# A change to a kernel

A Trainium2 kernel in raw Bass. Each change is traced through the code before it is run; then its result is given, and at the end why.

## The kernel

This version passes the check below. Parts that the changes do not touch are left out, as marked.

~~~python
from collections import namedtuple
from contextlib import ExitStack, contextmanager
import numpy as np
import concourse.bass as bass
import concourse.mybir as mybir
F32 = mybir.dt.float32
F32R = mybir.dt.float32r
BF16 = mybir.dt.bfloat16
I32 = mybir.dt.int32
U8 = mybir.dt.uint8
ALU = mybir.AluOpType
ACT = mybir.ActivationFunctionType
# ... lines 13 to 129 left out
def attention(nc, st, name, heads, hd, cross, w, bias=None, plus_one=False, mask=None, mask_dram=None,
# ... lines 131 to 172 left out
        for i, (kind, part) in enumerate(parts):
# ... lines 174 to 177 left out
    with ExitStack() as ctx:
# ... lines 179 to 213 left out
        sems = ["xcur_ready", "ctx_ready", "kern_ready", "side_ready", "side_copied0", "side_copied1", "q_rotated", "k_rotated", "rope_step",
                "q_spread", "scores_ready", "masked_ready", "max_ready", "exp_done", "probs_turned", "probsT_ready", "values_done",
                "rsum_ready", "rinv_ready", "o_ready", "mask_loaded", "mask_ready", "bd_loaded", "first_tap", "tap_done", "sm_ready",
                "pool_tap", "rows_dve", "summed", "x_summed", "bias_added"]
        with turns_of(nc, B // per_turn) as turn, stage_sems(nc, sems + NORM_SEMS, looped=B > per_turn) as s, nc.Block(no_gpsimd_drain=True) as block:
# ... lines 219 to 246 left out
            def _(sp):
                for j in range(per_turn):
# ... lines 249 to 253 left out
                    if bd is not None:
                        if j >= 2:
                            sp.wait_ge(s.masked_ready, (j - 1) * groups)
# ... lines 257 to 325 left out
            def _(pe):
# ... lines 327 to 365 left out
                def scores(n):
# ... lines 367 to 378 left out
                    if again >= 0:
                        if masked:
                            pe.wait_ge(s.masked_ready, again + 1)
# ... lines 382 to 497 left out
            def _(dve):
# ... lines 499 to 542 left out
                def maxima(n):
# ... lines 544 to 549 left out
                    if masked:
# ... lines 551 to 563 left out
                        dve.tensor_tensor(s_sb[:, n % 2], rows, m, ALU.add).then_inc(s.masked_ready, 1)
                        dve.wait_ge(s.masked_ready, n + 1)
# ... lines 566 to 608 left out
def quad_attention(nc, st, name, w, bias=None, plus_one=False, rope=None, mask_dram=None):
# ... lines 610 to 617 left out
    with ExitStack() as ctx:
# ... lines 619 to 642 left out
        sems = ["vals_set", "probs_set", "shift_set", "x_biased",
# ... lines 644 to 647 left out
                "k_stored0", "k_stored1", "q_stored0", "q_stored1", "k_loaded0", "k_loaded1", "k_loaded2", "q_loaded0", "q_loaded1", "q_loaded2", "mask_loaded0", "mask_loaded1", "mask_ready", "masked_ready"]
        with stage_sems(nc, sems + NORM_SEMS) as s, nc.Block(no_gpsimd_drain=True) as block:
# ... lines 650 to 832 left out
            def _(pe):
# ... lines 834 to 874 left out
                def scores(h):
# ... lines 876 to 889 left out
                    if h >= 2:
                        pe.wait_ge(s.exp_done if mask_dram is None else s.masked_ready, h - 1)
# ... lines 892 to 955 left out
            def _(act):
# ... lines 957 to 977 left out
                def exponentials(h):
                    n, a = divmod(h, 2)
                    act.wait_ge(s.max_ready if mask_dram is None else s.masked_ready, h + 1)
# ... lines 981 to 1014 left out
            def _(dve):
# ... lines 1016 to 1078 left out
                def maxima(h):
                    n, a = divmod(h, 2)
                    dve.wait_ge(s.scores_ready, h + 1)
                    if mask_dram is not None:
# ... lines 1083 to 1089 left out
                        for i in range(2):
# ... lines 1091 to 1093 left out
                            if i == 1:
                                last.then_inc(s.masked_ready, 1)
# ... lines 1096 to 1130 left out
                    if h < halves:
                        maxima(h)
                    if i == 0 and j > 0:
                        inverses(j - 1)
                    if i == 3 and j > 0:
                        outputs(j - 1)
                    if i == 6 and j > 0:
                        normalise_vector(dve, norm, s, j - 1)
                    for x in items[h][1]:
                        copy_out(x)
                    if 0 <= h - 1 < halves:
                        copy_turned(h - 1)
                    for x in items[h][2]:
                        copy_out(x)
def self_heads(nc, st, name, w, bias=None, mask=None, conv=None, xT=None, inner=None, between=None):
    H, HD = 16, 16
    G = PER_QUAD
    T_BANK, O_BANK, SIDE = 4, 6, 7
    HALF = B // 2
    AHEAD, STAGED = 2, 4
    xT = st.XT if xT is None else xT
    with ExitStack() as ctx:
        def sb(n, shape, dt=F32):
            return ctx.enter_context(nc.sbuf_tensor(f"{name}_{n}", shape, dt))
        norm = all_batches(nc, ctx, st, f"{name}_heads")
        q_pad = sb("q_pad", [P, 2, KT, B, S])
        kT = sb("kT", [P, KT, B, S])
        vals = sb("vals", [S, 2, KT * G, 2 * 2, HD])
        s_sb = sb("s_sb", [S, 3, G, S])
        probs = sb("probs", [S, 3, G, S])
        probsT = sb("probsT", [S, 2, G, G * S])
        nmax = sb("nmax", [S, 3, G])
        rsum, rinv = sb("rsum", [S, B, H]), sb("rinv", [S, B, H])
        rinv_wide = sb("rinv_wide", [S, 2, D])
        r_sb, o_norm = sb("r_sb", [P, 2, KT * S]), sb("o_norm", [P, 2, KT * S])
        if inner:
            norm.xnew = norm.resid
        staged = sb("staged", [S, STAGED, H // 2, REL]) if between else None
        bd = sb("bd", [S, 2, H, S]) if between else None
        kept = sb("kept", [S, 3, G, S + 2]) if conv else None
        taps = sb("taps", [S, 2, H * 3 * TAP_PITCH]) if conv else None
        sems = ["vals_set", "kept_set", "x_biased", "q_ready", "q_even_copied", "q_odd_copied", "k_ready", "k_copied", "v_ready", "v_copied",
                "scores_ready", "masked_ready", "exp_done", "turned", "even_copied", "odd_copied", "values_done",
                "inv_ready", "inv_widened", "inv_spread", "inv_copied", "o_ready", "y_added",
                "kept_ready", "conv_ready", "taps_loaded0", "taps_loaded1", "x_summed",
                "bd_ready", "bd_first_copied", "bd_second_copied", "bd_stored0", "bd_stored1", "bd_stored2", "bd_stored3", "bd_loaded0", "bd_loaded1"]
        with stage_sems(nc, sems + NORM_SEMS) as s, nc.Block(no_gpsimd_drain=True) as block:
            x_b = lambda j: st.X[:, j, :]
            head = lambda r, n: 8 * (n // 2) + 2 * r + n % 2
            score_bank = lambda r: st.ps[0:S, r, 0:G * S].rearrange("q (n k) -> q n k", n=G)
            turned_tile = lambda g: st.ps[0:S, T_BANK + g % 2, 0:G * S]
            o_tile = st.ps[:, O_BANK, 0:KT * S]
            side = st.ps[:, SIDE]
            side_order = []
            for j in range(B + 2):
                side_order += [("y", j - 2, 0)] if j >= 2 else []
                side_order += [("inv", j - 1, 0)] if 1 <= j <= B else []
                side_order += [("v", j + 1, 0)] if j + 1 < B else []
                side_order += [("k", 1, j)] if j < KT else []
                side_order += [("turn_x", j - 2, 0)] if j >= 2 else []
            order = slice(None, None, -1) if conv else slice(None)
            def front_bank(kind, half, part):
                if kind == "k" and half > 0 or kind == "v" and half > 0:
                    return SIDE
                return {"k": 4, "q": 6, "v": 0}[kind] + part if half == 0 else 4 + part
            before = dict(zip(side_order[1:], side_order[:-1]))
            def wait_side(pe, x):
                if x not in before:
                    pe.wait_ge(s.q_even_copied, KT)
                    pe.wait_ge(s.q_odd_copied, KT)
                    return
                kind, j, part = before[x]
                if kind == "k":
                    pe.wait_ge(s.k_copied, KT * j + part + 1)
                elif kind == "v":
                    pe.wait_ge(s.v_copied, j + 1)
                elif kind == "inv":
                    pe.wait_ge(s.inv_copied, j + 1)
                elif kind == "y":
                    pe.wait_ge(s.y_added, j + 1)
# ... lines 1211 to 1217 stand in the diff
                unit = part // 2
                if unit >= STAGED:
                    eng.wait_ge(bd_stored[unit % STAGED], 16 * (unit // STAGED))
            def load(sp, j):
                for unit in (2 * j, 2 * j + 1):
                    sp.wait_ge(bd_stored[unit % STAGED], 16 * (unit // STAGED + 1))
                if j >= 2:
                    sp.wait_ge(s.masked_ready, G * (j - 1))
                sp.dma_start(bd[:, j % 2], between.skewed(j)).then_inc(bd_loaded[j % 2], 16)
            if between:
                @block.sync
                def _(sp):
                    def store(j):
                        for unit in (2 * j, 2 * j + 1):
                            sp.wait_ge(s.bd_first_copied, 2 * unit + 2)
                            sp.wait_ge(s.bd_second_copied, 2 * unit + 2)
                            sp.dma_start(between.rows(j)[:, (unit % 2) * (H // 2):(unit % 2 + 1) * (H // 2), :], staged[:, unit % STAGED]).then_inc(bd_stored[unit % STAGED], 16)
                    for j in range(AHEAD):
                        store(j)
                    for j in range(AHEAD):
                        load(sp, j)
                    for j in range(AHEAD, B):
                        store(j)
                        load(sp, j)
            if conv:
                @block.sync
                def _(sp):
                    for j in range(B):
                        if j >= 2:
                            sp.wait_ge(s.conv_ready, G * (j - 1))
                        sp.dma_start(taps[:, j % 2, :], conv.windows(j)).then_inc((s.taps_loaded0, s.taps_loaded1)[j % 2], 16)
            @block.gpsimd
            def _(pool):
                if conv:
                    pool.memset(kept[:], 0.0).then_inc(s.kept_set, 1)
                pool.memset(vals[:], 0.0).then_inc(s.vals_set, 1)
                if bias is not None:
                    for j in range(B):
                        pool.tensor_tensor(norm.resid[:, j, :], x_b(j), bias, ALU.add).then_inc(s.x_biased, 1)
                for j in range(B):
                    pool.wait_ge(s.inv_ready, j + 1)
                    if j >= 2:
                        pool.wait_ge(s.inv_spread, j - 1)
                    pool.tensor_copy(rinv_wide[:, j % 2, :].rearrange("q (h d) -> q h d", d=HD),
                                     rinv[:, j, :].unsqueeze(2).to_broadcast([S, H, HD])).then_inc(s.inv_widened, 1)
                    rstd_pool(pool, norm, s, j)
                    if inner:
                        pool.tensor_tensor(x_b(j), norm.resid[:, j, :], x_b(j), ALU.add).then_inc(s.x_summed, 1)
                        if j == B - 1:
                            pool.wait_ge(s.x_summed, j + 1)
            @block.tensor
            def _(pe):
                def project(kind, j, part):
                    bank = front_bank(kind, j, part)
                    if kind in ("q", "k"):
                        for k in range(KT):
                            last = pe.matmul(st.ps[:, bank, 0:HALF * S], (w.q if kind == "q" else w.k)[:, k, part * P:(part + 1) * P],
                                             xT[:, k, j * HALF:(j + 1) * HALF, :], start=(k == 0), stop=(k == KT - 1))
                        last.then_inc(s.q_ready if kind == "q" else s.k_ready, 1)
                    else:
                        for k in range(KT):
                            last = pe.matmul(st.ps[0:S, bank, 0:D], xT[:, k, j, :], w.v[:, k, :], start=(k == 0), stop=(k == KT - 1))
                        last.then_inc(s.v_ready, 1)
                def on_the_side(kind, j, part=0):
                    wait_side(pe, (kind, j, part))
                    if kind in ("k", "v"):
                        project(kind, j, part)
                    elif kind == "inv":
                        pe.wait_ge(s.inv_widened, j + 1)
                        for m in range(KT):
                            last = pe.matmul(side[:, m * S:(m + 1) * S], rinv_wide[:, j % 2, m * P:(m + 1) * P], st.ident[0:S, 0:S], start=True, stop=True)
                        last.then_inc(s.inv_spread, 1)
                    elif kind == "y":
                        pe.wait_ge(s.o_ready, j + 1)
                        for m in range(KT):
                            last = pe.matmul(side[0:S, 0:D], o_norm[:, j % 2, m * S:(m + 1) * S], w.o[:, m, :], start=(m == 0), stop=(m == KT - 1))
                        last.then_inc(s.y_ready, 1)
                    else:
                        pe.wait_ge(s.xnew_ready, j + 1)
                        for k in range(KT):
                            last = pe.transpose(side[:, k * S:(k + 1) * S], norm.xnew[:, j, k * P:(k + 1) * P], st.ident[0:S, 0:S])
                        last.then_inc(s.xnew_turned, 1)
                def positions(part):
                    j, q = divmod(part, 4)
                    m = q // 2
                    if part % (4 * HALF) == 0:
# ... lines 1304 to 1312 stand in the diff
                    for par in range(2):
                        for i in range(2):
                            r = 2 * (q % 2) + i
                            group = slice(SLOT * r, SLOT * (r + 1))
                            last = pe.matmul(st.ps[0:S, bd_bank(part) + i, par * REL:(par + 1) * REL], q_pad[group, par, m, j, :], between.pT[group, m, :],
                                             start=True, stop=True, tile_position=(SLOT * r, 0))
                    last.then_inc(s.bd_ready, 1)
                def scores(j):
                    if between:
                        pe.wait_ge(s.bd_first_copied, min(4 * (j + AHEAD), 4 * B))
                        pe.wait_ge(s.bd_second_copied, min(4 * (j + AHEAD), 4 * B))
                    if j == 0:
                        pe.wait_ge(s.v_copied, 1)
                    if j % HALF == 0:
                        pe.wait_ge(s.k_copied, KT * (j // HALF + 1))
                        pe.wait_ge(s.q_even_copied, KT * (j // HALF + 1))
                        pe.wait_ge(s.q_odd_copied, KT * (j // HALF + 1))
                    if j > 0:
                        pe.wait_ge(s.masked_ready, G * j)
                    for n in range(G):
                        m, par = divmod(n, 2)
                        for r in range(G):
                            group = slice(SLOT * r, SLOT * (r + 1))
                            last = pe.matmul(score_bank(r)[:, n, :], q_pad[group, par, m, j, :], kT[group, m, j, :], start=True, stop=True,
                                             tile_position=(SLOT * r, 0))
                    last.then_inc(s.scores_ready, 1)
                def convolve(g):
                    j, r = divmod(g, G)
                    if r == 0:
                        pe.wait_ge((s.taps_loaded0, s.taps_loaded1)[j % 2], 16 * (j // 2 + 1))
                    pe.wait_ge(s.kept_ready, g + 1)
                    for n in range(G):
                        for c in range(3):
                            first = ((G * r + n) * 3 + c) * TAP_PITCH
                            last = pe.matmul(score_bank(r)[:, n, :], taps[:, j % 2, first:first + S], kept[:, g % 3, n, c:c + S],
                                             start=(c == 0), stop=(c == 2))
                    last.then_inc(s.conv_ready, 1)
                def turn(g):
                    pe.wait_ge(s.exp_done, g + 1)
                    if g < 2:
                        pe.wait_ge(s.q_even_copied, 2 * KT)
                        pe.wait_ge(s.q_odd_copied, 2 * KT)
                    else:
                        pe.wait_ge((s.even_copied, s.odd_copied)[g % 2], g // 2)
                    for n in range(G):
                        last = pe.transpose(turned_tile(g)[:, n * S:(n + 1) * S], probs[:, g % 3, n, :], st.ident[0:S, 0:S])
                    last.then_inc(s.turned, 1)
                def values(j):
                    pe.wait_ge(s.even_copied, 2 * j + 2)
                    pe.wait_ge(s.odd_copied, 2 * j + 2)
                    pe.wait_ge(s.v_copied, j + 1)
                    if j > 0:
                        pe.wait_ge(s.o_ready, j)
                    for n in range(G):
                        m, par = divmod(n, 2)
                        for r in range(G):
                            last = pe.matmul(st.ps[SLOT * r:SLOT * (r + 1), O_BANK, m * S:(m + 1) * S],
                                             vals[:, j % 2, m * G + r, 2 * par:2 * par + 2, :], probsT[:, j % 2, r, n * S:(n + 1) * S],
                                             start=(par == 0), stop=(par == 1), tile_position=(0, SLOT * r))
                    last.then_inc(s.values_done, 1)
                for part in range(KT):
                    project("k", 0, part)
                for part in range(KT):
                    project("q", 0, part)
                if between:
                    pe.wait_ge(s.k_copied, KT)
                    for part in range(4 * AHEAD):
                        positions(part)
                    pe.wait_ge(s.bd_first_copied, 4 * AHEAD)
                    pe.wait_ge(s.bd_second_copied, 4 * AHEAD)
                project("v", 0, 0)
                for j in range(B + 2):
                    if j == 0 or conv and j < B:
                        scores(j)
                    if j == 0:
                        for part in range(KT):
                            project("q", 1, part)
                    if 1 <= j <= B:
                        turn(G * j - 2)
                    if j >= 2:
                        on_the_side("y", j - 2)
                    if conv and j < B:
                        convolve(G * j)
                    if 1 <= j <= B:
                        turn(G * j - 1)
                    if conv and j < B:
                        convolve(G * j + 1)
                    if 1 <= j <= B:
                        values(j - 1)
                    more = between and j + AHEAD < B
                    if more:
                        positions(4 * (j + AHEAD))
                    if 1 <= j <= B:
                        on_the_side("inv", j - 1)
                    if more:
                        positions(4 * (j + AHEAD) + 1)
                    if j < B:
                        if conv:
                            convolve(G * j + 2)
                        turn(G * j)
                    if more:
                        positions(4 * (j + AHEAD) + 2)
                    if j + 1 < B:
                        on_the_side("v", j + 1)
                    if j < KT:
                        on_the_side("k", 1, j)
                    if more:
                        positions(4 * (j + AHEAD) + 3)
                    if not conv and j + 1 < B:
                        scores(j + 1)
                    if j < B:
                        if conv:
                            convolve(G * j + 3)
                        turn(G * j + 1)
                    if j >= 2:
                        on_the_side("turn_x", j - 2)
            @block.scalar
            def _(act):
                def copy_q(j):
                    act.wait_ge(s.q_ready, KT * j + 2)
                    ps = st.ps[:, front_bank("q", j, 1), 0:HALF * S].rearrange("p (b t) -> p b t", t=S)
                    for par in range(2):
                        act.activation(q_pad[:, par, 1, j * HALF:(j + 1) * HALF, order], ps, ACT.Copy, scale=st.minus_quarter16[:, par:par + 1]).then_inc(s.q_odd_copied, 1)
                def copy_out(kind, j, part=0):
                    if kind == "k":
                        act.wait_ge(s.k_ready, KT * j + part + 1)
                        act.activation(kT[:, part, j * HALF:(j + 1) * HALF, :].rearrange("p b t -> p (b t)"),
                                       st.ps[:, front_bank("k", j, part), 0:HALF * S], ACT.Copy).then_inc(s.k_copied, 1)
                    elif kind == "inv":
                        act.wait_ge(s.inv_spread, j + 1)
                        act.activation(r_sb[:, j % 2, :], side[:, 0:KT * S], ACT.Copy).then_inc(s.inv_copied, 1)
                    else:
                        act.wait_ge(s.xnew_turned, j + 1)
                        act.activation(inner.turned[:, :, j, :] if inner else st.XT[:, :, j, :], side[:, 0:KT * S].rearrange("p (k t) -> p k t", k=KT), ACT.Copy).then_inc(s.x_stored, 1)
                def copy_positions(part):
                    act.wait_ge(s.bd_ready, part + 1)
                    wait_staged(act, part)
                    act.activation(staged_tile(part, 1), bd_tile(part, 1), ACT.Copy).then_inc(s.bd_second_copied, 1)
                def exponentials(g):
                    j, r = divmod(g, G)
                    act.wait_ge(s.masked_ready, g + 1)
                    if g >= 3:
                        act.wait_ge(s.turned, g - 2)
                    for n in range(G):
                        hd = head(r, n)
                        last = act.activation(probs[:, g % 3, n, :], s_sb[:, g % 3, n, :], ACT.Exp, scale=-1.0, bias=nmax[:, g % 3, n:n + 1],
                                              accum_out=rsum[:, j, hd:hd + 1])
                    last.then_inc(s.exp_done, 1)
                def copy_turned(g):
                    j, r = divmod(g, G)
                    act.wait_ge(s.turned, g + 1)
                    if j >= 2:
                        act.wait_ge(s.values_done, j - 1)
                    act.activation(probsT[:, j % 2, r, :], turned_tile(g), ACT.Copy).then_inc(s.odd_copied, 1)
                for part in range(KT):
                    copy_out("k", 0, part)
                copy_q(0)
                if between:
                    for part in range(4 * AHEAD):
                        copy_positions(part)
                for j in range(B + 2):
                    if conv and 1 <= j <= B:
                        exponentials(G * j - 1)
                    if not conv and j < B:
                        exponentials(G * j)
                    if 1 <= j <= B:
                        copy_turned(G * j - 1)
                    if j < B:
                        if conv:
                            exponentials(G * j)
                        else:
                            exponentials(G * j + 1)
                    if 1 <= j <= B:
                        copy_out("inv", j - 1)
                    more = between and j + AHEAD < B
                    if more:
                        copy_positions(4 * (j + AHEAD))
                    if j == 0:
                        copy_q(1)
                    if j < B:
                        exponentials(G * j + (1 if conv else 2))
                    if more:
                        copy_positions(4 * (j + AHEAD) + 1)
                        copy_positions(4 * (j + AHEAD) + 2)
                    if j < KT:
                        copy_out("k", 1, j)
                    if j < B:
                        exponentials(G * j + (2 if conv else 3))
                    if more:
                        copy_positions(4 * (j + AHEAD) + 3)
                    if j < B:
                        copy_turned(G * j + 1)
                    if j >= 2:
                        copy_out("turn_x", j - 2)
            @block.vector
            def _(dve):
                def copy_q(j):
                    dve.wait_ge(s.q_ready, KT * j + 1)
                    ps = st.ps[:, front_bank("q", j, 0), 0:HALF * S].rearrange("p (b t) -> p b t", t=S)
                    for par in range(2):
                        dve.tensor_scalar(q_pad[:, par, 0, j * HALF:(j + 1) * HALF, order], ps, st.minus_quarter16[:, par:par + 1], None, ALU.mult).then_inc(s.q_even_copied, 1)
                def copy_positions(part):
                    dve.wait_ge(s.bd_ready, part + 1)
                    wait_staged(dve, part)
                    dve.tensor_copy(staged_tile(part, 0), bd_tile(part, 0)).then_inc(s.bd_first_copied, 1)
                def copy_values(j):
                    dve.wait_ge(s.v_ready, j + 1)
                    if j == 0:
                        dve.wait_ge(s.vals_set, 1)
                    if j >= 2:
                        dve.wait_ge(s.values_done, j - 1)
                    heads = lambda t: t.rearrange("k (g c d) -> k g c d", c=2, d=HD)
                    dve.tensor_copy(vals[:, j % 2, :, 0:4:3, :], heads(st.ps[0:S, front_bank("v", j, 0), 0:D])).then_inc(s.v_copied, 1)
                def keep(g):
                    j, r = divmod(g, G)
                    dve.wait_ge(s.scores_ready, j + 1)
                    if g == 0:
                        dve.wait_ge(s.kept_set, 1)
                    if g >= 3:
                        dve.wait_ge(s.conv_ready, g - 2)
                    dve.tensor_tensor(kept[:, g % 3, :, 1:S + 1], score_bank(r), conv.keep.unsqueeze(1).to_broadcast([S, G, S]), ALU.mult).then_inc(s.kept_ready, 1)
                def maxima(g):
                    j, r = divmod(g, G)
                    if conv:
                        dve.wait_ge(s.conv_ready, g + 1)
                    else:
                        dve.wait_ge(s.scores_ready, j + 1)
                    if g >= 3:
                        dve.wait_ge(s.exp_done, g - 2)
                    if between and r == 0:
                        dve.wait_ge(bd_loaded[j % 2], 16 * (j // 2 + 1))
                    for n in range(G):
                        if between:
                            add = bd[:, j % 2, head(r, n), :]
                        else:
                            add = conv.mask if conv else mask
                        last = dve.tensor_tensor_reduce(s_sb[:, g % 3, n, :], score_bank(r)[:, n, :], add, 1.0, -3 * MASKED,
                                                        ALU.add, ALU.min, nmax[:, g % 3, n:n + 1])
                    last.then_inc(s.masked_ready, 1)
                def copy_turned(g):
                    j, r = divmod(g, G)
                    dve.wait_ge(s.turned, g + 1)
                    if j >= 2:
                        dve.wait_ge(s.values_done, j - 1)
                    dve.tensor_copy(probsT[:, j % 2, r, :], turned_tile(g)).then_inc(s.even_copied, 1)
                def inverses(j):
                    dve.wait_ge(s.exp_done, G * (j + 1))
                    dve.reciprocal(rinv[:, j, :], rsum[:, j, :]).then_inc(s.inv_ready, 1)
                def outputs(j):
                    dve.wait_ge(s.values_done, j + 1)
                    dve.wait_ge(s.inv_copied, j + 1)
                    dve.tensor_tensor(o_norm[:, j % 2, :], o_tile, r_sb[:, j % 2, :], ALU.mult).then_inc(s.o_ready, 1)
                def add_output(j):
                    dve.wait_ge(s.y_ready, j + 1)
                    if bias is not None:
                        dve.wait_ge(s.x_biased, j + 1)
                    dve.tensor_tensor(norm.resid[:, j, :], side[0:S, 0:D], x_b(j) if bias is None else norm.resid[:, j, :], ALU.add).then_inc(s.y_added, 1)
                    dve.wait_ge(s.y_added, j + 1)
                    norm_stats_vector(dve, norm, s, j)
                copy_q(0)
                if between:
                    for part in range(4 * AHEAD):
                        copy_positions(part)
                copy_values(0)
                for j in range(B + 2):
                    if j < B:
                        if conv:
                            keep(G * j)
                            keep(G * j + 1)
                        else:
                            maxima(G * j)
                    if j == 0:
                        copy_q(1)
                    if 1 <= j <= B:
                        inverses(j - 1)
                        copy_turned(G * j - 2)
                    if j < B:
                        maxima(G * j + (0 if conv else 1))
                        if conv:
                            keep(G * j + 2)
                    if j >= 2:
                        add_output(j - 2)
                    more = between and j + AHEAD < B
                    if more:
                        copy_positions(4 * (j + AHEAD))
                    if j < B:
                        maxima(G * j + (1 if conv else 2))
                    if more:
                        copy_positions(4 * (j + AHEAD) + 1)
                    if j < B:
                        if conv:
                            keep(G * j + 3)
                    if j >= 2:
                        if inner:
                            dve.wait_ge(s.x_summed, j - 1)
                        normalise_vector(dve, norm, s, j - 2, *((inner.gain, inner.shift) if inner else ()))
                    if j < B:
                        maxima(G * j + (2 if conv else 3))
                    if conv and 1 <= j <= B:
                        outputs(j - 1)
                    if j < B:
                        copy_turned(G * j)
                    if more:
                        copy_positions(4 * (j + AHEAD) + 2)
                    if j + 1 < B:
                        copy_values(j + 1)
                    if more:
                        copy_positions(4 * (j + AHEAD) + 3)
                    if conv and j < B:
                        maxima(G * j + 3)
                    if not conv and 1 <= j <= B:
                        outputs(j - 1)
def wide_heads(nc, st, name, w, bias):
    H, HD, PAIRS, T = 16, 64, 8, 3
    rows = [min(KROWS, KEYS - t * KROWS) for t in range(T)]
    T_BANK, O_BANK, SIDE, SIDES = 2, 4, 5, 3
    K_RING = 4
    PER_HALF = PAIRS // 2
    VW = PER_HALF * P
    pairs = B * PAIRS
    halves = 2 * B
    items = {p: [[], [], []] for p in range(-3, pairs + 2 * PAIRS)}
    for half in range(1, halves):
        for t in range(T):
            items[PER_HALF * half - 2 + t][1].append(("v", half, t))
    for jj in range(1, B // 2):
        for g in range(PER_HALF):
            items[PAIRS * (2 * jj - 1) + 2 * g + 2][2].append(("q", jj, g))
    for j in range(B):
        items[PAIRS * (j + 1) + 5][2].append(("y", j, 0))
        items[PAIRS * (j + 1) + 7][2].append(("turn_x", j, 0))
    last_slot = max(p for p in items if any(items[p]))
    front = [("q", 0, g) for g in range(PER_HALF)] + [("v", 0, t) for t in range(T)]
    side_order = front + [x for p in range(last_slot + 1) for part in items[p] for x in part]
    place = {x: c for c, x in enumerate(side_order)}
    side_bank = lambda x: SIDE + place[x] % SIDES
    with ExitStack() as ctx:
        def sb(n, shape, dt=F32):
            return ctx.enter_context(nc.sbuf_tensor(f"{name}_{n}", shape, dt))
        norm = all_batches(nc, ctx, st, f"{name}_heads")
        qT = sb("qT", [P, PAIRS, 2, S])
        kT = sb("kT", [P, K_RING, KEYS])
        vals = sb("vals", [KROWS, 2, T, VW])
        probs = sb("probs", [S, 3, 2, T * KROWS])
        probsT = sb("probsT", [KROWS, 2, 2, T * S])
        nmax = sb("nmax", [S, 2, 2])
        rsum, rinv = sb("rsum", [S, 2, 2]), sb("rinv", [S, 2, 2])
        o_norm = sb("o_norm", [P, 2, PAIRS * S])
        bias_rows = sb("bias_rows", [S, D])
        v_high, v_low = sb("v_high", [P, KT, PAIRS * P]), sb("v_low", [P, KT, PAIRS * P])
        x_high, x_low = sb("x_high", [P, 2, KT, KEYS + 1]), sb("x_low", [P, 2, KT, KEYS + 1])
        r = lambda ap: ap.bitcast(F32R)
        sems = ["probs_set", "bias_made", "bias_ready", "x_biased", "q_ready", "q_copied", "v_ready", "v_copied",
                "scores_ready", "max_ready", "exp_done", "turned", "even_copied", "odd_copied", "values_done", "o_copied",
                "inv_ready", "scaled", "y_added", "spare_set", "v_high_set", "v_low_set", "x_high_set", "x_low_set",
                "k_loaded0", "k_loaded1", "k_loaded2", "k_loaded3"]
        with stage_sems(nc, sems + NORM_SEMS) as s, nc.Block(no_gpsimd_drain=True) as block:
            x_b = lambda j: st.X[:, j, :]
            pair_tile = st.ps[0:S, 0:2, 0:KEYS]
            turned_tile = lambda i: st.ps[0:KROWS, T_BANK + i, 0:T * S]
            o_tile = st.ps[:, O_BANK, 0:PER_HALF * S]
            k_loaded = [s.k_loaded0, s.k_loaded1, s.k_loaded2, s.k_loaded3]
            @block.sync
            def _(sp):
                for p in range(pairs):
                    if p >= K_RING:
                        sp.wait_ge(s.scores_ready, p - K_RING + 1)
                    sp.dma_start(kT[:, p % K_RING, :], st.keys64[p]).then_inc(k_loaded[p % K_RING], 16)
            def wait_side(pe, x):
                if place[x] < SIDES:
                    return
                kind, n, part = side_order[place[x] - SIDES]
                if kind == "q":
                    pe.wait_ge(s.q_copied, PER_HALF * n + part + 1)
                elif kind == "v":
                    pe.wait_ge(s.v_copied, T * n + part + 1)
                elif kind == "y":
                    pe.wait_ge(s.y_added, n + 1)
                else:
                    pe.wait_ge(s.x_stored, n + 1)
            @block.gpsimd
            def _(pool):
                pool.tensor_copy(r(x_high[:, :, :, KEYS]), st.head_mask[64].unsqueeze(1).to_broadcast([P, 2, KT])).then_inc(s.spare_set, 1)
                pool.tensor_copy(r(x_low[:, :, :, KEYS]), st.head_mask[64].unsqueeze(1).to_broadcast([P, 2, KT])).then_inc(s.spare_set, 1)
                pool.memset(probs[:], 0.0).then_inc(s.probs_set, 1)
                pool.wait_ge(s.bias_ready, 1)
                for j in range(B):
                    pool.tensor_tensor(norm.resid[:, j, :], x_b(j), bias_rows[:], ALU.add).then_inc(s.x_biased, 1)
                for j in range(B):
                    rstd_pool(pool, norm, s, j)
            @block.tensor
# ... lines 1704 to 2022 left out
def l1_attn(nc, st, dram):
# ... lines 2024 to 2033 left out
    with ExitStack() as ctx:
# ... lines 2035 to 2191 left out
        with ExitStack() as ctx2:
# ... lines 2193 to 2198 left out
            KEY_TILES, KEYS_AHEAD, STAGED, KEY_LAG = 8 * B, 6, 3, 5
# ... lines 2200 to 2687 left out
        self.before, self.ones = sb("before", [S, S]), sb("ones", [S, S])
# ... lines 2689 to 3891 left out
~~~

## The check

Each version is built for the chip and then run in the instruction-level simulator with its race detector on. The run must end, and the outputs must be finite and agree with the reference within bounds. A version can fail by a data race, a semaphore race, a deadlock, NaN or inf, wrong values, a read of memory that it has not written, or a refusal by the build. The simulator fills memory that was never written with NaN and refuses most reads of bytes that still belong to an earlier tile.

## Change 1, to the kernel above

~~~diff
--- before.py
+++ after.py
@@ -1211,7 +1211,7 @@
                 else:
                     pe.wait_ge(s.x_stored, j + 1)
             bd_stored, bd_loaded = (s.bd_stored0, s.bd_stored1, s.bd_stored2, s.bd_stored3), (s.bd_loaded0, s.bd_loaded1)
-            bd_bank = lambda part: 2 * (part % 4) if part < 4 * AHEAD else 0
+            bd_bank = lambda part: 2 * (part % 4) if part < 4 * AHEAD else 2 * (part % 2)
             bd_tile = lambda part, i: st.ps[0:S, bd_bank(part) + i, 0:2 * REL]
             staged_tile = lambda part, i: staged[:, part // 2 % STAGED, 4 * (part % 2) + 2 * i:4 * (part % 2) + 2 * i + 2, :].rearrange("q h r -> q (h r)")
             def wait_staged(eng, part):
@@ -1304,9 +1304,10 @@
                         pe.wait_ge(s.q_even_copied, KT * (j // HALF + 1))
                         pe.wait_ge(s.q_odd_copied, KT * (j // HALF + 1))
                     if part >= 4 * AHEAD:
-                        pe.wait_ge(s.masked_ready, G * (j - AHEAD) + 2)
-                        pe.wait_ge(s.bd_first_copied, part)
-                        pe.wait_ge(s.bd_second_copied, part)
+                        pe.wait_ge(s.masked_ready, G * (j - AHEAD) + (4 if part % 2 else 2))
+                        if q >= 2:
+                            pe.wait_ge(s.bd_first_copied, part - 1)
+                            pe.wait_ge(s.bd_second_copied, part - 1)
                     elif part >= 4:
                         pe.wait_ge(s.bd_first_copied, part - 3)
                         pe.wait_ge(s.bd_second_copied, part - 3)
~~~

### Trace

1. Diff in order.
   - Hunk 1: `bd_bank` for `part >= 4 * AHEAD` becomes `2 * (part % 2)`. Even parts keep PSUM banks 0 and 1, and odd parts move to banks 2 and 3. `bd_tile` follows through `bd_bank`.
   - Hunk 2, in `positions`: the `masked_ready` threshold becomes `G * (j - AHEAD) + 4` for odd parts and stays `+ 2` for even ones. The waits on `bd_first_copied` and `bd_second_copied` drop from `part` to `part - 1`, and apply only for `q >= 2`.

2. Constants. `maxima` runs up to `G*j + 3`, `divmod(part, 4)` counts four parts per batch, and `score_bank(r)` uses r = 0..3, so G = 4. AHEAD = 2, so the new branch starts at part 8 (j = 2, q = 0). The value of B is in lines left out, but `more = between and j + AHEAD < B` needs B > 2. Stronger: with B = 4, `part % (4 * HALF) == 0` would make part 8 wait for the second `copy_q` on ScalarE, which is queued behind `copy_positions(8)`. The passing code would then stick on this path, so B exceeds 4.

3. Banks: do the new odd-part writes hit live scores? `positions` writes `bd_bank(part) + i`, so part 9 writes banks 2 and 3. These hold `score_bank(2)` and `score_bank(3)` of batch 0, read by `maxima(2)` and `maxima(3)`. Only `maxima` raises `masked_ready`, once per group, so value 4 means both reads are over. The new threshold protects both banks. The output operands are the same shape in another bank, so nothing new arises in legality.

4. Buffer reuse: part 10 returns to banks 0 and 1 after part 8, and waits for both copied counts at 9, meaning the copies of parts 0..8. That closes it. Part 11 waits for 10, covering part 9. Part 8 has q = 0 and no copied wait, but the front already executes `pe.wait_ge(s.bd_first_copied, 4 * AHEAD)` and its twin. For part 12 (q = 0) the last user of banks 0 and 1 before `scores(1)` was part 10. `scores(1)` waits for both copied counts at `min(4 * (j + AHEAD), 4 * B)` = 12, so part 10 is drained by then.

5. Can the raised threshold be reached? TensorE in trip j = 0 issues `scores(0)`, two `project("q", 1, part)`, `positions(8)`, then `positions(9)`. For part 8 the wait is 4 * 0 + 2 = 2, and for part 9 it is 4 * 0 + 4 = 4. So `positions(9)` needs `maxima(0)` to `maxima(3)` complete before its matmuls, whose last raises `bd_ready` to 10.

6. VectorE in trip 0, in program order: `maxima(0)`, `copy_q(1)`, `maxima(1)`, `copy_positions(8)`, `maxima(2)`, `copy_positions(9)`, `normalise_vector` only for j >= 2, then `maxima(3)`. After `maxima(1)`, `masked_ready` is 2, so `positions(8)` runs and `bd_ready` is 9. `copy_positions(8)` proceeds, with `wait_staged` asking 16 on `bd_stored0`, which the sync queue's `store(0)` supplies. `maxima(2)` brings `masked_ready` to 3; its g is below 3, so no `exp_done` wait applies.

7. Next on VectorE is `copy_positions(9)`, beginning `dve.wait_ge(s.bd_ready, part + 1)`, that is 10. Only `positions(9)` gives the tenth increment, and it waits for `masked_ready` 4. The fourth increment comes from `maxima(3)`, queued on VectorE behind `copy_positions(9)`. The Trainium skill's PSUM page calls the VectorE queue strict FIFO and keeps matmuls in program order, so neither can step past its wait.

8. Can another engine break the cycle? ScalarE performs `copy_positions(8)`, `copy_q(1)`, `exponentials(2)` at `masked_ready` 3, then its own `copy_positions(9)`, also waiting for `bd_ready` 10. GpSimd waits for `inv_ready`, from a later VectorE instruction. The sync queue waits for more copied counts. None raises `masked_ready` or `bd_ready`. In the earlier version part 9 needed only `masked_ready` 2 plus the copies of part 8, all ahead of the VectorE wait.

9. Weighing: the bank assignment and drained-copy counts close, and no unordered access shows before the stop. The cycle `positions(9)` → `maxima(3)` → `copy_positions(9)` → `positions(9)` holds on every schedule, in the first trip taking the `between` path. The caller passing `between` is in lines left out, but this diff acts only there. The forecast is a deadlock with TensorE at `masked_ready` 4 and VectorE at `bd_ready` 10.

Verdict before the run: it deadlocks (chance of passing: 3 in 100).

### Result

The version deadlocked.

~~~text
DeadlockException: Deadlock detected!
simulate(): machine quiescent with 29 timeline(s) still parked — deadlock:
  core 0 I-12106: parked on SemWait { wait: SyncWait { sync_type: semaphore, id: 154, ant_name: Some("bd_first_copied"), wait_mode: sem_ge_imm, wait_value: Some(10), wait_reg: None }, receive_overhead_ns: 0 }
  core 0 I-12169: parked on SemWait { wait: SyncWait { sync_type: semaphore, id: 142, ant_name: Some("inv_ready"), wait_mode: sem_ge_imm, wait_value: Some(1), wait_reg: None }, receive_overhead_ns: 35 }
  core 0 I-12320: parked on SemWait { wait: SyncWait { sync_type: semaphore, id: 136, ant_name: Some("masked_ready"), wait_mode: sem_ge_imm, wait_value: Some(4), wait_reg: None }, receive_overhead_ns: 29 }
[cut]
~~~

## Trying a fix

Step 7 found it: the message's `masked_ready` 4 is TensorE in `positions(9)`, and `bd_first_copied` 10 waits for VectorE's blocked `copy_positions(9)`. VectorE must issue `maxima(3)` first; lowering the threshold would expose bank 3, so the odd copy moves behind it.

~~~diff
--- before.py
+++ after.py
@@ -1599,6 +1599,4 @@
                     if j < B:
                         maxima(G * j + (1 if conv else 2))
-                    if more:
-                        copy_positions(4 * (j + AHEAD) + 1)
                     if j < B:
                         if conv:
@@ -1610,4 +1608,6 @@
                     if j < B:
                         maxima(G * j + (2 if conv else 3))
+                    if more:
+                        copy_positions(4 * (j + AHEAD) + 1)
                     if conv and 1 <= j <= B:
                         outputs(j - 1)
~~~

`maxima(G * j + 3)` needs only `exp_done` at `G * j + 1`, which ScalarE raises before its odd copy, so `masked_ready` reaches the threshold. `copy_turned(G * j)` stays behind the moved copy, matching TensorE's order, and copied counts keep their order. The new risk is `normalise_vector`, now ahead of `positions(9)`'s successors; its printed inputs come from earlier work. Left-out norm helpers leave a small doubt. Chance of passing: 93 in 100.

The patched version passed the check.

The run confirms that VectorE's later odd copy ends the deadlock under the raised threshold; on a chip the patched version was not run. It cures the order, giving up that copy's place before `maxima(3)`. Behind `copy_turned(G * j)` would be another place, untested. "needs only `exp_done`" is false: `maxima` also has `dve.wait_ge(s.scores_ready, j + 1)`. "now ahead of `positions(9)`'s successors" is false too: `normalise_vector` needs `j >= 2`, and part 9 belongs to trip 0. What it now precedes on VectorE, in trips with `j >= 2`, is the moved `copy_positions(4 * (j + AHEAD) + 1)`.

## Why change 1 failed

The rule is program order in the code plus the PSUM page: VectorE's queue is strict FIFO and matmuls keep program order. Before the change, part 9's threshold of 2 was met by `maxima(0)` and `maxima(1)`, both ahead of VectorE's wait. A chip would hang too; not run.

The trace in hindsight. The forecast was right. Steps 5 to 7 decided it, and they hold.

Step 8's sync queue "waits for more copied counts" is a printed park: `store(2)` starts with unit 4, and `2 * unit + 2` is 10. Its GpSimd wait on `inv_ready` is also printed, at 1.

The result settles step 9's doubt that `between` is used. B's value rests on left-out lines.

To carry over. When a change raises a semaphore threshold in one engine's queue, find the instruction that gives the last increment and list what stands before it on its own in-order queue; if one of those waits, directly or through other queues, for an instruction behind the raised wait, the kernel deadlocks.
